# A change to a kernel

A Trainium2 kernel in raw Bass. Each change is traced through the code before it is run; then its result is given, and at the end why.

## The inputs

The reference program's inputs, by name, type and shape:

~~~text
x: float32 [64, 64, 128]
ctx_1024: float32 [64, 64, 128]
mask_BxSx1_ff1: float32 [64, 64, 1]
mask_BxSx1024_bf0: bool [64, 64, 128]
mask_Bx1xSxS2_if1: int32 [64, 1, 64, 64]
mask_Bx1xSxS2_ik0: int32 [64, 1, 64, 64]
L0_xattn_content_bias: float32 [16, 64]
L0_xattn_position_bias: float32 [16, 64]
L0_xattn_Wq: float32 [128, 1024]
L0_xattn_Wk: float32 [128, 1024]
L0_xattn_Wv: float32 [128, 1024]
L0_xattn_Wr: float32 [128, 1024]
L0_xattn_Wo: float32 [1024, 128]
L0_xattn_ln1_g: float32 [128]
L0_xattn_ln1_b: float32 [128]
L0_xattn_W1: float32 [128, 512]
L0_xattn_b1: float32 [512]
L0_xattn_W2: float32 [512, 128]
L0_xattn_b2: float32 [128]
L0_xattn_ln2_g: float32 [128]
L0_xattn_ln2_b: float32 [128]
L1_xattn_msa_Wv: float32 [8, 8]
L1_xattn_msa_Wk: float32 [8, 8]
L1_xattn_msa_Wq: float32 [8, 8]
L1_xattn_msa_Wo: float32 [128, 128]
L1_xattn_msa_bo: float32 [128]
L1_xattn_ca_Wv: float32 [8, 8]
L1_xattn_ca_Wk: float32 [8, 8]
L1_xattn_ca_Wq: float32 [8, 8]
L1_xattn_ca_Wo: float32 [128, 128]
L1_xattn_ca_bo: float32 [128]
L1_xattn_ff_W1: float32 [512, 128]
L1_xattn_ff_b1: float32 [512]
L1_xattn_ff_W2: float32 [128, 512]
L1_xattn_ff_b2: float32 [128]
L1_xattn_ln1_g: float32 [128]
L1_xattn_ln1_b: float32 [128]
L1_xattn_ln2_g: float32 [128]
L1_xattn_ln2_b: float32 [128]
L1_xattn_ln3_g: float32 [128]
L1_xattn_ln3_b: float32 [128]
L2_xattn_Wt: float32 [128, 128]
L2_xattn_bt: float32 [128]
L2_xattn_Wv: float32 [128, 128]
L2_xattn_bv: float32 [128]
L2_xattn_Wg: float32 [128, 256]
L2_xattn_bg: float32 [128]
L2_xattn_gamma: float32 [128]
L2_xattn_beta: float32 [128]
L3_xattn_sa_ln_g: float32 [128]
L3_xattn_sa_ln_b: float32 [128]
L3_xattn_sa_in_w: float32 [384, 128]
L3_xattn_sa_in_b: float32 [384]
L3_xattn_sa_out_w: float32 [128, 128]
L3_xattn_sa_out_b: float32 [128]
L3_xattn_ca_q_ln_g: float32 [128]
L3_xattn_ca_q_ln_b: float32 [128]
L3_xattn_ca_kv_ln_g: float32 [128]
L3_xattn_ca_kv_ln_b: float32 [128]
L3_xattn_ca_in_w: float32 [384, 128]
L3_xattn_ca_in_b: float32 [384]
L3_xattn_ca_out_w: float32 [128, 128]
L3_xattn_ca_out_b: float32 [128]
L3_xattn_moe_ln_g: float32 [128]
L3_xattn_moe_ln_b: float32 [128]
L3_xattn_router_w: float32 [8, 128]
L3_xattn_router_b: float32 [8]
L3_xattn_e_fc1_w: float32 [8, 512, 128]
L3_xattn_e_fc1_b: float32 [8, 512]
L3_xattn_e_fc2_w: float32 [8, 128, 512]
L3_xattn_e_fc2_b: float32 [8, 128]
~~~

## The kernel

This version passes the check below. Parts that the changes do not touch are left out, as marked.

~~~python
from contextlib import ExitStack
import numpy as np
import concourse.bass as bass
from concourse import mybir
F32 = mybir.dt.float32
BF16 = mybir.dt.bfloat16
U8 = mybir.dt.uint8
I32 = mybir.dt.int32
U32 = mybir.dt.uint32
ALU = mybir.AluOpType
ACT = mybir.ActivationFunctionType
AX = mybir.AxisListType
P = 128
S = 64
D = 128
H = 16
KL = 128
DK = 64
HD = D // H
# ... lines 20 to 35 left out
def wait(e, sem, value):
    if not (isinstance(value, int) and value <= 0):
        e.wait_ge(sem, value)
def wait_alone(e, sem, value):
    wait(e, sem, value)
    e.nop(nofuse=True)
def opening(k):
    return isinstance(k, int) and k == -1
def walk(e, units, step):
    step(-1, 0, True, False, False)
    step(-1, 1, True, True, False)
    with e.Fori(0, units // 2 - 1) as k:
        step(k, 0, True, True, True)
# ... lines 49 to 54 stand in the diff
    NQ = NT // QT
    ctx = ExitStack()
    with ctx:
        def sb(name, shape, dt=F32):
            return ctx.enter_context(nc.sbuf_tensor("sb_" + name, shape, dt))
        sems = {}
        def sem(name):
            if name not in sems:
                sems[name] = ctx.enter_context(nc.semaphore("is_" + name))
            return sems[name]
        PS = ctx.enter_context(nc.psum_tensor("PS", [P, 8, 512], F32))
        X = sb("X", [P, NT, D])
        cols = sb("cols", [P, NCOLS])
        rows = sb("rows", [P, len(ROWS), D])
        ident = sb("ident", [P, P])
        twice = sb("twice", [S, P], BF16)
        token_mask = sb("token_mask", [P, NT])
# ... lines 72 to 92 left out
        def carve(shape, start=None):
            if start is not None:
# ... lines 95 to 106 left out
        loads = [(cols[:, :], a["cols"]), (rows[:, :, :], a["rows"].partition_broadcast(P)),
                 (ident[:, :], a["ident"]), (token_mask[:, :], a["token_mask"]),
# ... lines 109 to 111 left out
                 (X[:, :, :], a["x"].rearrange("(t b) s d -> (b s) t d", b=2))]
# ... lines 113 to 155 left out
        def l0_sync(e, c):
# ... lines 157 to 185 left out
            def step(k, u, head, front, back):
                n = 2 * k + u
                if head and opening(k):
                    load_tokens(k, u, n + 2)
                if front:
                    shift_relative(n + 1)
                if head and not opening(k):
                    load_tokens(k, u, n + 2)
            walk(e, NT, step)
        def l0_pool(e, c):
            e.memset(half_power[:, :], -0.5)
            e.wait_ge(sem("params_loaded"), 16 * len(loads))
            for i in range(2):
                e.tensor_copy(twice[:, S * i:S * i + S], ident[0:S, 0:S])
            meet(e, 0)
            e.memset(rel_sb[:, :, 0:1], 0.0).then_inc(sem("l0_rel_pad"), 1)
            def step(k, u, head, front, back):
                if head:
                    m = 2 * k + u + 2
                    e.wait_ge(sem(f"l0_mask_loaded{u}"), 16 * (k + 2))
                    wait_alone(e, sem("l0_rows_done"), 4 * (m - 1))
                    e.tensor_scalar(mask_bias[:, u], mask8[:, u], MASKED, None, ALU.mult)\
                        .then_inc(sem("l0_mask_ready"), 1)
            walk(e, NT, step)
        def l0_tensor(e, c):
# ... lines 211 to 237 left out
            def step(k, u, head, front, back):
# ... lines 239 to 257 left out
                def transpose_probs(b):
                    e.wait_ge(sem("l0_probs_ready"), 2 * n + b + 1)
                    for g in range(2):
                        o = drained(2 * b + g)
                        for i in range(4):
                            ins = e.transpose(o[:, i * P:i * P + P], probs[:, u, b, 4 * g + i], ident[:, :])
# ... lines 264 to 287 left out
                if front:
                    e.wait_ge(sem("l0_projections_drained"), use_qk(m, 3) + 1)
                    e.wait_ge(sem("l0_mask_ready"), m + 1)
                    for g in range(4):
# ... lines 292 to 296 left out
                        e.matmul(o.rearrange("p (i k) -> p i k", i=4), twice[:, :],
                                 mask_bias[:, v, b].unsqueeze(1).to_broadcast([S, 4, KL]),
# ... lines 299 to 304 left out
            def transpose_kv(k, u, m):
                e.wait_ge(sem(f"l0_kv_loaded{u}"), 32 * (k + 2))
                wait(e, sem("l0_projections_drained"), use_head(m) - 1)
                for b in range(2):
                    ins = e.transpose(PS[:, u, b * P:b * P + P], kv_tok[:, u, b], ident[:, :])
                ins.then_inc(sem("l0_projected"), 1)
            walk(e, NT, step)
        def l0_vector(e, c):
            e.wait_ge(sem("l0_weights_loaded"), 16 * len(l0_loads))
            e.tensor_copy(pb_wide, pbT.unsqueeze(2).to_broadcast([DK, H, P])).then_inc(sem("l0_pb_wide"), 1)
# ... lines 315 to 336 left out
            def step(k, u, head, front, back):
# ... lines 338 to 342 left out
                def normalise(b):
                    e.wait_ge(sem("l0_exp_done"), 2 * n + b + 1)
                    e.reciprocal(row_inv[:, u, b], row_sum[:, u, b]).then_inc(sem("l0_inv_ready"), 1)
                    e.wait_ge(sem("l0_inv_ready"), 2 * n + b + 1)
                    e.tensor_tensor(probs[:, u, b], probs[:, u, b],
                                    row_inv[:, u, b].unsqueeze(2).to_broadcast([P, 8, KL]), ALU.mult)\
                        .then_inc(sem("l0_probs_ready"), 1)
                if front:
                    wait(e, sem("l0_rel_written"), 32 * m)
                    for g in range(4):
# ... lines 353 to 355 left out
                        e.tensor_tensor(rel_sb[:, 4 * g:4 * g + 4, 1:KL + 1],
                                        PS[:, (shift + g) % 2].rearrange("p (i k) -> p i k", i=4),
                                        rel_bias[:, 4 * g:4 * g + 4], ALU.add)\
# ... lines 359 to 363 left out
                if front:
                    wait(e, sem("l0_scores_done"), 4 * m)
                    for g in range(4):
                        e.wait_ge(sem("l0_projected"), use_qk(m, g) + 1)
                        e.tensor_tensor(qkT[:, :, 4 * g:4 * g + 4].rearrange("p b i q -> p i b q"),
                                        PS[:, (shift + g) % 2].rearrange("p (i b q) -> p i b q", i=4, b=2),
                                        key_bias[:, 4 * g:4 * g + 4].unsqueeze(2).unsqueeze(3)
                                        .to_broadcast([P, 4, 2, S]), ALU.add)\
                            .then_inc(sem("l0_projections_drained"), 1)
                if back:
                    e.wait_ge(sem("l0_out_done"), n + 1)
                    xn = X[:, bass.ds(n, 1)].rearrange("p a d -> p (a d)")
                    e.tensor_tensor(xn, xn, PS[:, 2 + u, 0:D], ALU.add).then_inc(sem("l0_out_added"), 1)
                if front:
                    e.wait_ge(sem("l0_rel_read"), 32 * m + 32)
                    for g in range(4):
                        b = g // 2
                        wait_alone(e, sem("l0_scores_done"), 4 * m + g + 1)
                        for i in range(4):
                            hp = 4 * (g % 2) + i
                            ins = e.tensor_tensor_reduce(probs[:, v, b, hp], PS[:, 4 + g, i * KL:i * KL + KL],
                                                         rel_shifted[:, b, hp], 1.0, LOWEST, ALU.add, ALU.max,
                                                         row_max[:, v, b, hp:hp + 1])
                        ins.then_inc(sem("l0_rows_done"), 1)
                        if g % 2:
                            e.wait_ge(sem("l0_rows_done"), 4 * m + g + 1)
                            e.tensor_scalar(neg_max[:, v, b], row_max[:, v, b], -SCALE0, None, ALU.mult)\
# ... lines 391 to 393 left out
            walk(e, NT, step)
        def l0_scalar(e, c):
            meet(e, 0)
            def step(k, u, head, front, back):
                n = 2 * k + u
                if back:
                    for b in range(2):
                        for g in range(2):
                            j = 2 * b + g
                            e.wait_ge(sem("l0_context_done"), 8 * n + j + 1)
                            if j == 0:
                                wait(e, sem("l0_context_done"), 8 * n)
                            e.activation(probsT[:, b, 512 * g:512 * g + 512], PS[:, 2 + (u + j) % 2], ACT.Copy)\
                                .then_inc(sem("l0_context_drained"), 1)
                    wait(e, sem("l0_out_done"), n)
                    for g in range(2):
                        for b in range(2):
                            j = 4 + 2 * g + b
                            e.wait_ge(sem("l0_context_done"), 8 * n + j + 1)
                            e.activation(pkvT[:, 8 * g:8 * g + 8, S * b:S * b + S],
                                         PS[:, 2 + (u + j) % 2].rearrange("p (h q) -> p h q", h=8), ACT.Copy)\
                                .then_inc(sem("l0_context_drained"), 1)
                if front:
                    m, v = n + 1, 1 - u
                    for b in range(2):
                        e.wait_ge(sem("l0_max_ready"), 2 * m + b + 1)
                        for hp in range(8):
                            ins = e.activation(probs[:, v, b, hp], probs[:, v, b, hp], ACT.Exp,
                                               bias=neg_max[:, v, b, hp:hp + 1], scale=SCALE0,
                                               accum_out=row_sum[:, v, b, hp:hp + 1])
                        ins.then_inc(sem("l0_exp_done"), 1)
            walk(e, NT, step)
        y_tok = carve((2, D), 0)
        c_tok = carve((2, D))
        c_norm = carve((2, D))
# ... lines 429 to 441 left out
        v_ones = sb("v_ones", [P, 2, 2, H, HD + 1])
        att_probs = carve((2, 2, 8, S))
        att_max = carve((2, 2, 8))
        att_probsT = carve((2, 4, P))
        den_inv = carve((2, 8))
        att_ctx = carve((2, 8, HD))
        att_ctxT = carve((2, 2, S))[0:S]
        mask_int = ctx.enter_context(nc.sbuf_tensor("mask_int", [S, 2, 2, S], I32))
        att_mask = ctx.enter_context(nc.sbuf_tensor("att_mask", [S, 2, 2, S], BF16))
        SCALE1, SCALE3 = float(D) ** -0.5, float(HD) ** -0.5
        ATT = [
            dict(name="msa", i=0, g="ln02_g", b="ln02_b", token_mask=True, mask="mask1", mi=0, cross=None,
                 bias="msa_bo", scale=SCALE1),
            dict(name="ca1", i=1, g="ln11_g", b="ln11_b", token_mask=False, mask="mask2", mi=1, cross=0,
                 bias="ca1_bo", scale=SCALE1),
            dict(name="sa", i=2, pre=("sa_g", "sa_b"), mask=None, cross=None, bias="sa_bo", scale=SCALE3,
                 qkb=("sa_bq", "sa_bk"), vb="sa_bv"),
            dict(name="ca", i=3, pre=("caq_g", "caq_b"), mask=None, cross=1, cnorm=("cakv_g", "cakv_b"),
                 bias="ca_bo", scale=SCALE3, qkb=("ca_bq", "ca_bk"), vb="ca_bv"),
        ]
        def tile(t):
# ... lines 463 to 469 stand in the diff
                        wait_alone(e, sem("att_c_normed"), m - 1)
                    else:
                        wait_alone(e, sem("att_transposed"), c["i"] * NT + m - 1)
                    e.dma_start(c_tok[:, u], ctx_in[bass.ds(2 * m, 2)].rearrange("b s d -> (b s) d"))\
                        .then_inc(sem(f"att_c_loaded{u}"), 16)
                if head and masked:
                    wait_alone(e, sem("att_mask_ready"), c["mi"] * NT + m - 1)
                    e.dma_start(mask_int[:, u], a[masked][bass.ds(2 * m, 2)].rearrange("b s k -> s b k"))\
                        .then_inc(sem(f"att_mask_loaded{u}"), 16)
            walk(e, NT, step)
# ... lines 480 to 486 stand in the diff
                    e.wait_ge(sem("att_qk_kept"), m + 1)
                    wait(e, sem("att_scores_done"), 2 * (m - 1))
                    e.tensor_tensor(k_masked[:, v], k_sb[:, v].rearrange("p (b k) -> p b k", b=2).unsqueeze(2)
                                    .to_broadcast([P, 2, 4, S]),
                                    col("place").unsqueeze(1).unsqueeze(3).to_broadcast([P, 2, 4, S]), ALU.mult)\
                        .then_inc(sem("att_k_masked"), 1)
                if head:
                    m = base + n + 2
                    parts = 2 if norm_cross else 1
                    wait_alone(e, sem("att_moments"), m + 1)
                    e.tensor_scalar(var_eps[:, u, 0:parts], moments[:, u, 0:parts, 1], EPS, None, ALU.add)\
# ... lines 498 to 501 left out
                    if c["mask"]:
                        mm = c["mi"] * NT + n + 2
                        kk = (c["mi"] * NT) // 2 + k
                        e.wait_ge(sem(f"att_mask_loaded{u}"), 16 * (kk + 2))
                        wait_alone(e, sem("att_scores_done"), 2 * (m - 1))
                        e.tensor_scalar(att_mask[:, u], mask_int[:, u], 0.0, MASKED, ALU.is_equal, ALU.mult)\
                            .then_inc(sem("att_mask_ready"), 1)
                    e.wait_ge(sem("att_normed"), m + 1)
                    xn = tile(n + 2)
                    e.tensor_tensor(xn, xn if "pre" in c else y_tok[:, u], row(c["bias"]), ALU.add)\
                        .then_inc(sem("att_base_ready"), 1)
            walk(e, NT, step)
        def att_tensor(e, c):
            base = c["i"] * NT
# ... lines 516 to 522 stand in the diff
                    e.wait_ge(sem("att_T_kept"), m + 1)
                    wait(e, sem("att_qk_kept"), m)
                    wait(e, sem("att_v_ready"), m)
                    src = yT if cross is None else cT
                    e.matmul(PS[:, 1, 0:P], wq, yT[:, v], start=True, stop=True)
                    e.matmul(PS[:, 1, P:2 * P], wk, src[:, v], start=True, stop=True)
                    for b in range(2):
                        for half in range(2):
# ... lines 531 to 536 stand in the diff
                        for i in range(4):
# ... lines 538 to 543 stand in the diff
                    if c["mask"]:
                        e.wait_ge(sem("att_mask_ready"), m - base + c["mi"] * NT + 1)
                    for b in range(2):
                        wait(e, sem("att_shifted"), 2 * m + b - 1)
                        o = PS[:, 2 + b]
                        if c["mask"]:
                            e.matmul(o.rearrange("p (i k) -> p i k", i=8), twice[:, :],
                                     att_mask[:, v, b].unsqueeze(1).to_broadcast([S, 8, S]),
# ... lines 552 to 556 left out
                        ins.then_inc(sem("att_scores_done"), 1)
                if back:
                    e.wait_ge(sem("att_probsT_kept"), 2 * n + 2)
                    wait(e, sem("att_ctx_ready"), n)
                    for b in range(2):
                        for i in range(4):
                            for gg in range(2):
                                h = 4 * (2 * (i // 2) + gg) + 2 * (i % 2)
                                ins = e.matmul(PS[S * gg:S * gg + S, 6, (4 * b + i) * 18:(4 * b + i) * 18 + 18],
# ... lines 566 to 596 stand in the diff
            if c["i"] == 0:
                e.memset(v_ones[:, :], 0.0).then_inc(sem("att_v_zeroed"), 1)
                e.wait_ge(sem("att_v_zeroed"), 1)
                for u in range(2):
                    for half in range(2):
# ... lines 602 to 608 stand in the diff
                    e.bn_stats(y_stats[:, u], tile(m - base)).then_inc(sem("att_stats"), 1)
                    wait_alone(e, sem("att_stats"), m + 1)
                    ins = e.bn_aggr(moments[:, u, 0], y_stats[:, u])
                    if norm_cross:
                        e.wait_ge(sem(f"att_c_loaded{u}"), 16 * (cross * NT // 2 + k + 2))
                        e.bn_stats(c_stats[:, u], c_tok[:, u]).then_inc(sem("att_c_stats"), 1)
                        wait_alone(e, sem("att_c_stats"), m - base + 1)
                        ins = e.bn_aggr(moments[:, u, 1], c_stats[:, u])
                    ins.then_inc(sem("att_moments"), 1)
                if front:
                    m, v = n + 1, 1 - u
                    e.wait_ge(sem("att_qk_kept"), m + 1)
                    wait(e, sem("att_scores_done"), 2 * (m - 1))
                    e.tensor_tensor(q_masked[:, v], q_sb[:, v].rearrange("p (b q) -> p b q", b=2).unsqueeze(2)
                                    .to_broadcast([P, 2, 4, S]),
                                    col("group").unsqueeze(1).unsqueeze(3).to_broadcast([P, 2, 4, S]), ALU.mult)\
                        .then_inc(sem("att_q_masked"), 1)
                    if cross == 0:
                        e.tensor_reduce(pooled[:, bass.ds(2 * (m - base), 2)],
                                        cT[:, v].rearrange("p (b s) -> p b s", b=2), AX.X, ALU.add)
                    e.wait_ge(sem("att_projected"), m + 1)
                    wait(e, sem("att_pv_done"), m - 1)
                    for half in range(2):
                        r = slice(S * half, S * half + S)
                        to = v_ones[r, v].rearrange("p b (h two) w -> p (b h) two w", two=2)[:, :, half, 0:HD]
                        of = PS[r, 1, 2 * P:4 * P].rearrange("p (n two w) -> p n two w", two=2, w=HD)[:, :, half]
                        if "vb" in c:
                            for b in range(2):
                                vb = row(c["vb"])[r].rearrange("p (h two w) -> p h two w", two=2, w=HD)[:, :, half]
                                ins = e.tensor_tensor(to[:, 8 * b:8 * b + 8], of[:, 8 * b:8 * b + 8], vb, ALU.add)
# ... lines 639 to 660 stand in the diff
                    e.wait_ge(sem("att_inv_std"), m + 1)
                    wait(e, sem("att_transposed"), m - 1)
                    wait(e, sem("att_base_ready"), m - 1)
                    if "pre" in c:
                        if norm_cross:
                            e.tensor_scalar(c_norm[:, u], c_tok[:, u], moments[:, u, 1, 0:1], inv_std[:, u, 1:2],
                                            ALU.subtract, ALU.mult).then_inc(sem("att_c_normed"), 1)
                        e.tensor_scalar(y_tok[:, u], tile(m - base), mean, inv_std[:, u, 0:1],
                                        ALU.subtract, ALU.mult).then_inc(sem("att_normed"), 1)
                    else:
                        e.scalar_tensor_tensor(norm_a, tile(m - base), mean, row(c["g"]), ALU.subtract, ALU.mult)\
                            .then_inc(sem("att_scaled"), 1)
                        e.wait_ge(sem("att_scaled"), m + 1)
                        to = norm_b if c["token_mask"] else y_tok[:, u]
                        ins = e.scalar_tensor_tensor(to, norm_a, inv_std[:, u, 0:1], row(c["b"]), ALU.mult, ALU.add)
                        if c["token_mask"]:
                            ins.then_inc(sem("att_biased"), 1)
# ... lines 678 to 693 stand in the diff
                    e.wait_ge(sem("att_projected"), m + 1)
                    wait(e, sem("att_q_masked"), m - 1)
                    wait(e, sem("att_k_masked"), m - 1)
                    for i, (to, of) in enumerate(((q_sb, PS[:, 1, 0:P]), (k_sb, PS[:, 1, P:2 * P]))):
                        if "qkb" in c:
                            ins = e.activation(to[:, v], of, ACT.Identity, bias=col(c["qkb"][i]))
# ... lines 700 to 716 stand in the diff
                    if cross == 0:
                        wait(e, sem("att_v_ready"), n + 1)
                    for i, (to, of, gb) in enumerate(((yT, PS[:, 0, 0:P], c.get("pre")),
                                                      (cT, PS[:, 0, P:2 * P], c.get("cnorm")))[:1 if cross is None else 2]):
                        if gb:
                            ins = e.activation(to[:, u], of, ACT.Identity, bias=col(gb[1]), scale=col(gb[0]))
# ... lines 723 to 735 stand in the diff
        q_moments = carve((2, QT, 2))
        q_var_eps = carve((2, QT))
        q_inv_std = carve((2, QT))
        qn_a = carve((QT, D))
        qn_b = carve((QT, D))
        quad_end = taken[0]
        def tiles(m):
            return X[:, bass.ds(QT * m, QT)]
        def quad_norm_pool(e, base, k, u):
            m = base + 2 * k + u + 2
            wait_alone(e, sem("quad_moments"), m + 1)
            e.tensor_scalar(q_var_eps[:, u], q_moments[:, u, :, 1], EPS, None, ALU.add).then_inc(sem("quad_var_eps"), 1)
# ... lines 748 to 750 left out
        def quad_moments_vector(e, base, k, u):
            m = base + 2 * k + u + 2
            for t in range(QT):
                ins = e.bn_stats(q_stats[:, u, t], X[:, bass.ds(QT * (m - base) + t, 1)].rearrange("p a d -> p (a d)"))
# ... lines 755 to 759 left out
        def quad_norm_vector(e, base, k, u, gb, masked, done_before):
            m = base + 2 * k + u + 2
            e.wait_ge(sem("quad_inv_std"), m + 1)
            wait(e, sem("quad_transposed"), m - 1)
            if done_before is not None:
                wait(e, done_before, m - 1)
            one = lambda t: X[:, bass.ds(QT * (m - base) + t, 1)].rearrange("p a d -> p (a d)")
            if gb is None:
                for t in range(QT):
                    ins = e.tensor_scalar(q_tok[:, u, t], one(t), q_moments[:, u, t, 0:1], q_inv_std[:, u, t:t + 1],
                                          ALU.subtract, ALU.mult)
                ins.then_inc(sem("quad_normed"), 1)
                return
            for t in range(QT):
                ins = e.scalar_tensor_tensor(qn_a[:, t], one(t), q_moments[:, u, t, 0:1], row(gb[0]),
                                             ALU.subtract, ALU.mult)
            ins.then_inc(sem("quad_scaled"), 1)
            e.wait_ge(sem("quad_scaled"), m + 1)
            for t in range(QT):
                ins = e.scalar_tensor_tensor(qn_b[:, t] if masked else q_tok[:, u, t], qn_a[:, t],
                                             q_inv_std[:, u, t:t + 1], row(gb[1]), ALU.mult, ALU.add)
            if masked:
                ins.then_inc(sem("quad_shifted"), 1)
                e.wait_ge(sem("quad_shifted"), m + 1)
                ins = e.tensor_tensor(q_tok[:, u], qn_b, token_mask[:, bass.ds(QT * (m - base), QT)].unsqueeze(2)
                                      .to_broadcast([P, QT, D]), ALU.mult)
            ins.then_inc(sem("quad_normed"), 1)
        def quad_transpose_tensor(e, base, k, u):
            m = base + 2 * k + u + 2
            e.wait_ge(sem("quad_normed"), m + 1)
            wait(e, sem("quad_T_kept"), m)
            for t in range(QT):
                ins = e.transpose(PS[:, 0, P * t:P * t + P], q_tok[:, u, t], ident[:, :])
            ins.then_inc(sem("quad_transposed"), 1)
        def quad_keep_scalar(e, base, k, u, gb=None):
            m = base + 2 * k + u + 2
            e.wait_ge(sem("quad_transposed"), m + 1)
            if gb:
                ins = e.activation(qT[:, u], PS[:, 0], ACT.Identity, bias=col(gb[1]), scale=col(gb[0]))
            else:
                ins = e.activation(qT[:, u], PS[:, 0], ACT.Copy)
# ... lines 801 to 804 left out
        def ff_pool(e, c):
            def step(k, u, head, front, back):
                if head:
                    m = 2 * k + u + 2
                    quad_norm_pool(e, c["q"] * NQ, k, u)
                    e.wait_ge(sem("quad_normed"), c["q"] * NQ + m + 1)
                    e.tensor_tensor(tiles(m), q_tok[:, u], row(c["b2"]).unsqueeze(1).to_broadcast([P, QT, D]), ALU.add)\
                        .then_inc(sem("ff_base_ready"), 1)
            walk(e, NQ, step)
        def ff_tensor(e, c):
            def step(k, u, head, front, back):
                n = c["i"] * NQ + 2 * k + u
                if front:
                    m, v = n + 1, 1 - u
                    e.wait_ge(sem("quad_T_kept"), (c["q"] - c["i"]) * NQ + m + 1)
                    for f in range(FC):
                        wait(e, sem("ff_h_ready"), FC * (m - 1) + f + 1)
                        e.matmul(PS[:, 1 + f], c["w1"][:, P * f:P * f + P], qT[:, v], start=True, stop=True)\
                            .then_inc(sem("ff_h_done"), 1)
                if back:
                    e.wait_ge(sem("ff_h_ready"), FC * n + FC)
                    wait(e, sem("ff_added"), n)
                    for t in range(QT):
                        for f in range(FC):
                            ins = e.matmul(PS[:, 5 + u, D * t:D * t + D], ff_h[:, u, f, P * t:P * t + P], c["w2"][:, f],
                                           start=(f == 0), stop=(f == FC - 1))
                    ins.then_inc(sem("ff_out_done"), 1)
                if head:
                    quad_transpose_tensor(e, c["q"] * NQ, k, u)
            walk(e, NQ, step)
        def ff_vector(e, c):
            base = c["q"] * NQ
            def step(k, u, head, front, back):
                n = c["i"] * NQ + 2 * k + u
                if head:
                    quad_moments_vector(e, base, k, u)
                    quad_norm_vector(e, base, k, u, c["norm"], c["masked"], sem("ff_base_ready"))
                if back:
                    e.wait_ge(sem("ff_out_done"), n + 1)
                    e.wait_ge(sem("ff_base_ready"), n + 1)
                    xs = tiles(n - c["i"] * NQ)
                    e.tensor_tensor(xs, xs, PS[:, 5 + u].rearrange("p (t d) -> p t d", t=QT), ALU.add)\
                        .then_inc(sem("ff_added"), 1)
            walk(e, NQ, step)
        def ff_scalar(e, c):
            def step(k, u, head, front, back):
                n = c["i"] * NQ + 2 * k + u
                if front:
                    m, v = n + 1, 1 - u
                    wait(e, sem("ff_out_done"), m - 1)
                    for f in range(FC):
                        e.wait_ge(sem("ff_h_done"), FC * m + f + 1)
                        e.activation(ff_h[:, v, f], PS[:, 1 + f], ACT.Relu, bias=col(c["b1"])[:, f:f + 1])\
                            .then_inc(sem("ff_h_ready"), 1)
                if head:
                    wait(e, sem("ff_h_done"), FC * (n + 1))
                    quad_keep_scalar(e, c["q"] * NQ, k, u)
            walk(e, NQ, step)
# ... lines 863 to 882 left out
        def l2_pool(e, c):
            def step(k, u, head, front, back):
                n = 2 * k + u
                if head:
                    quad_norm_pool(e, LQ * NQ, k, u)
                if back:
                    wait_alone(e, sem("l2_f_moments"), n + 1)
                    e.tensor_scalar(f_var_eps, f_moments[:, :, 1], EPS, None, ALU.add).then_inc(sem("l2_f_var_eps"), 1)
                    wait_alone(e, sem("l2_f_var_eps"), n + 1)
                    e.tensor_tensor(f_inv_std, f_var_eps, half_power[:, :], ALU.pow).then_inc(sem("l2_f_inv_std"), 1)
            walk(e, NQ, step)
        def l2_tensor(e, c):
# ... lines 895 to 898 left out
            def step(k, u, head, front, back):
                n = 2 * k + u
                if front:
                    m, v = n + 1, 1 - u
                    e.wait_ge(sem("quad_T_kept"), LQ * NQ + m + 1)
                    wait(e, sem("l2_tp_ready"), m)
                    e.matmul(PS[:, 1], w_l2[:, 0], qT[:, v], start=True, stop=True).then_inc(sem("l2_tp_done"), 1)
                    e.wait_ge(sem("l2_tp_ready"), m + 1)
                    wait(e, sem("l2_gate_summed"), m)
                    e.matmul(PS[:, 3], w_l2[:, 2], tp[:, v], start=True, stop=True).then_inc(sem("l2_gate_done"), 1)
                    e.wait_ge(sem("l2_tv_ready"), m + 1)
                    wait(e, sem("l2_agree_shifted"), m)
                    e.matmul(PS[:, 2], ones, tv.rearrange("p b s -> p (b s)"), start=True, stop=True)\
                        .then_inc(sem("l2_agree_done"), 1)
                if back:
                    e.wait_ge(sem("l2_fused"), n + 1)
                    wait(e, sem("l2_f_scaled"), n)
                    for t in range(QT):
                        ins = e.transpose(PS[:, 4, P * t:P * t + P], fused[:, u, P * t:P * t + P], ident[:, :])
                    ins.then_inc(sem("l2_f_transposed"), 1)
                if head:
                    quad_transpose_tensor(e, LQ * NQ, k, u)
            walk(e, NQ, step)
        def l2_vector(e, c):
            e.memset(ones, 1.0).then_inc(sem("l2_ones"), 1)
            e.tensor_scalar(neg_bg, col("bg"), -1.0, None, ALU.mult).then_inc(sem("l2_neg_bg"), 1)
            e.wait_ge(sem("l2_vis_kept"), 2)
            chain = [0]
            def step(k, u, head, front, back):
# ... lines 928 to 930 left out
                if front:
                    m, v = n + 1, 1 - u
                    wide = lambda x: x.unsqueeze(2).to_broadcast([P, NBU, S])
# ... lines 934 to 936 left out
                    e.tensor_tensor(tv, tp[:, v].rearrange("p (b s) -> p b s", b=NBU), of_unit(vis), ALU.mult)\
# ... lines 938 to 940 left out
                    e.tensor_reduce(l2_max, agree, AX.X, ALU.max).then_inc(sem("l2_max_ready"), 1)
                    e.wait_ge(sem("l2_max_ready"), m + 1)
                    e.tensor_tensor(weight, agree, wide(l2_max), ALU.subtract).then_inc(sem("l2_agree_shifted"), 1)
                    e.wait_ge(sem("l2_exp_done"), m + 1)
                    e.tensor_reduce(l2_sum, weight, AX.X, ALU.add).then_inc(sem("l2_sum_ready"), 1)
                    e.wait_ge(sem("l2_sum_ready"), m + 1)
                    e.reciprocal(l2_inv, l2_sum).then_inc(sem("l2_inv_ready"), 1)
                    e.wait_ge(sem("l2_inv_ready"), m + 1)
                    e.tensor_tensor(weight, weight, wide(l2_inv), ALU.mult).then_inc(sem("l2_weight_ready"), 1)
                    e.wait_ge(sem("l2_weight_ready"), m + 1)
                    e.tensor_tensor(part, weight, of_unit(vis_gate), ALU.mult).then_inc(sem("l2_part_ready"), 1)
                    e.tensor_tensor(wv, weight, of_unit(vis), ALU.mult).then_inc(sem("l2_wv_ready"), 1)
                    e.wait_ge(sem("l2_part_ready"), m + 1)
                    e.wait_ge(sem("l2_gate_done"), m + 1)
                    e.tensor_tensor(gate, part, PS[:, 3].rearrange("p (b s) -> p b s", b=NBU), ALU.add)\
                        .then_inc(sem("l2_gate_summed"), 1)
                    e.wait_ge(sem("l2_gate_exp"), m + 1)
                    e.tensor_scalar(part, gate, 1.0, None, ALU.add).then_inc(sem("l2_gate_den"), 1)
                    e.wait_ge(sem("l2_gate_den"), m + 1)
                    e.reciprocal(tv, part).then_inc(sem("l2_gate_ready"), 1)
                    e.wait_ge(sem("l2_gate_ready"), m + 1)
                    e.wait_ge(sem("l2_wv_ready"), m + 1)
                    e.tensor_tensor(part, tv, wv, ALU.mult).then_inc(sem("l2_gated"), 1)
                    e.wait_ge(sem("l2_gated"), m + 1)
                    wait(e, sem("l2_f_transposed"), m - 1)
                    e.tensor_tensor(fused[:, v].rearrange("p (b s) -> p b s", b=NBU), part,
                                    qT[:, v].rearrange("p (b s) -> p b s", b=NBU), ALU.add)\
# ... lines 968 to 979 left out
                if back:
                    e.wait_ge(sem("l2_f_moments"), n + 1)
                    for t in range(QT):
                        ins = e.scalar_tensor_tensor(qn_b[:, t], PS[:, 4, P * t:P * t + P], f_moments[:, t, 0:1],
                                                     row("l2_g"), ALU.subtract, ALU.mult)
# ... lines 985 to 991 left out
        def l2_scalar(e, c):
            e.wait_ge(sem("l2_vis_done"), 1)
            e.activation(vis, PS[:, 5, 0:NB], ACT.Identity, bias=col("bv"), scale=1.0 / S).then_inc(sem("l2_vis_kept"), 1)
            e.wait_ge(sem("l2_vis_done"), 2)
            e.activation(vis_gate, PS[:, 5, 128:128 + NB], ACT.Copy).then_inc(sem("l2_vis_kept"), 1)
            e.wait_ge(sem("l2_neg_bg"), 1)
            def step(k, u, head, front, back):
                n = 2 * k + u
                if front:
                    m, v = n + 1, 1 - u
                    e.wait_ge(sem("l2_tp_done"), m + 1)
                    wait(e, sem("l2_gate_done"), m - 1)
                    wait(e, sem("l2_tv_ready"), m - 1)
                    e.activation(tp[:, v], PS[:, 1], ACT.Identity, bias=col("bt")).then_inc(sem("l2_tp_ready"), 1)
                    e.wait_ge(sem("l2_agree_shifted"), m + 1)
                    e.activation(weight, weight, ACT.Exp, scale=2.0).then_inc(sem("l2_exp_done"), 1)
                    e.wait_ge(sem("l2_gate_summed"), m + 1)
                    e.activation(gate, gate, ACT.Exp, scale=-1.0, bias=neg_bg).then_inc(sem("l2_gate_exp"), 1)
                if head:
                    wait(e, sem("l2_tp_done"), n + 1)
                    wait(e, sem("l2_fused"), n + 1)
                    quad_keep_scalar(e, LQ * NQ, k, u)
# ... lines 1014 to 1028 left out
            def step(k, u, head, front, back):
                if head:
                    quad_norm_pool(e, MQ * NQ, k, u)
# ... lines 1032 to 1076 left out
        def moe_vector(e, c):
            def step(k, u, head, front, back):
# ... lines 1079 to 1082 left out
                if front:
# ... lines 1084 to 1094 left out
                    e.tensor_tensor(gap, top[:, :, 1], top[:, :, 0], ALU.subtract).then_inc(sem("moe_gap_ready"), 1)
# ... lines 1096 to 1101 left out
                    e.tensor_scalar(gap_den, gap_exp, 1.0, None, ALU.add).then_inc(sem("moe_den_ready"), 1)
# ... lines 1103 to 1108 left out
                    e.reciprocal(gates[:, 0], gap_den).then_inc(sem("moe_gate0_ready"), 1)
                    e.wait_ge(sem("moe_gate0_ready"), m + 1)
                    e.tensor_tensor(gates[:, 1], gap_exp, gates[:, 0], ALU.mult).then_inc(sem("moe_gate1_ready"), 1)
# ... lines 1112 to 1117 left out
                    e.tensor_tensor(mix[:, v], hit[:, 0], hit[:, 1], ALU.add).then_inc(sem("moe_mix_ready"), 1)
# ... lines 1119 to 1137 left out
        def moe_scalar(e, c):
            def step(k, u, head, front, back):
                n = 2 * k + u
                m, v = n + 1, 1 - u
                if front:
                    e.wait_ge(sem("moe_gap_ready"), m + 1)
                    wait(e, sem("moe_gate1_ready"), m)
                    e.activation(gap_exp, gap, ACT.Exp).then_inc(sem("moe_gap_exp"), 1)
                for x in range(NE):
                    if back:
                        if x:
                            wait(e, sem("moe_down_done"), n * NE + x - 1)
                        for f in range(FC):
                            e.wait_ge(sem("moe_h_done"), (n * NE + x) * FC + f + 1)
                            e.activation(e_h[:, x % 2, f], PS[:, 2 + f], ACT.Gelu,
                                         bias=col("e_b1")[:, FC * x + f:FC * x + f + 1]).then_inc(sem("moe_h_ready"), 1)
                    if front and x == 1:
                        e.wait_ge(sem("moe_mixT_done"), m + 1)
                        wait(e, sem("moe_biases_done"), m)
                        e.activation(mixT.rearrange("p t c -> p (t c)"), PS[0:NE, 1], ACT.Copy)\
                            .then_inc(sem("moe_mixT_kept"), 1)
                    if head and x == 7:
                        wait(e, sem("moe_h_done"), (n + 1) * NE * FC)
                        quad_keep_scalar(e, MQ * NQ, k, u, ("moe_g", "moe_b"))
            walk(e, NQ, step)
        def moe_sync(e, c):
            def step(k, u, head, front, back):
                n = 2 * k + u
                if back:
                    wait_alone(e, sem("moe_added"), (n + 1) * NE)
                    e.dma_start(out[bass.ds(NBU * n, NBU)].rearrange("(t b) s d -> (b s) t d", b=2), tiles(n))\
                        .then_inc(sem(f"out_written{u}"), 16)
# ... lines 1170 to 1181 left out
        def _(e):
# ... lines 1183 to 1189 left out
            else:
                e.dma_start(out.rearrange("(t b) s d -> (b s) t d", b=2), X[:, :, :]).then_inc(sem("out_written"), 16)
# ... lines 1192 to 1293 left out
~~~

## The check

Each version is built for the chip and then run in the instruction-level simulator with its race detector on. The run must end, and the outputs must be finite and agree with the reference within bounds. A version can fail by a data race, a semaphore race, a deadlock, NaN or inf, wrong values, a read of memory that it has not written, or a refusal by the build. The simulator fills memory that was never written with NaN and refuses most reads of bytes that still belong to an earlier tile. The race detector takes semaphore waits and drains, with what follows from them, as order. Queue order serves between TensorE's matmuls and transposes, except in the row-tile case below; on another engine it does not order a compute instruction's write after an earlier compute instruction's read, whatever the distance. It also counts as data races, when nothing orders them, two engines on one PSUM bank and 32-partition quadrant, reads included; two matmuls from different row tiles of one tiling mode into one bank and quadrant; and two Pool instructions in which different Q7 cores both read or both write the same 16 partitions, the cores being counted from each operand's start partition. A wait on an engine's compute instruction covers its earlier compute instructions. Most reads of SBUF or PSUM bytes last written under another tensor's name are refused, padding included.

## Change 1, to the kernel above

~~~diff
--- before.py
+++ after.py
@@ -49,6 +49,17 @@
         step(k, 1, True, True, True)
     step(units // 2 - 1, 0, False, True, True)
     step(units // 2 - 1, 1, False, False, True)
+def walk_late(e, units, step):
+    step(-1, 0, True, False, False, False)
+    step(-1, 1, True, True, False, False)
+    step(0, 0, True, True, True, False)
+    step(0, 1, True, True, True, True)
+    with e.Fori(1, units // 2 - 1) as k:
+        step(k, 0, True, True, True, True)
+        step(k, 1, True, True, True, True)
+    step(units // 2 - 1, 0, False, True, True, True)
+    step(units // 2 - 1, 1, False, False, True, True)
+    step(units // 2, 0, False, False, False, True)
 def build(nc, a, out, phases=None):
     NB = a["x"].shape[0]
     NT = NB * S // P
@@ -463,7 +474,7 @@
             return X[:, bass.ds(t, 1)].rearrange("p a d -> p (a d)")
         def att_sync(e, c):
             cross, masked = c["cross"], c["mask"]
-            def step(k, u, head, front, back):
+            def step(k, u, head, front, back, late=False):
                 m = 2 * k + u + 2
                 if head and cross is not None:
                     if "cnorm" in c:
@@ -480,7 +491,7 @@
         def att_pool(e, c):
             base = c["i"] * NT
             norm_cross = "cnorm" in c
-            def step(k, u, head, front, back):
+            def step(k, u, head, front, back, late=False):
                 n = 2 * k + u
                 if front:
                     m, v = base + n + 1, 1 - u
@@ -516,7 +527,7 @@
             cross, norm_cross = c["cross"], "cnorm" in c
             wq, wk, wv = (w_att[c["name"]][:, i] for i in range(3))
             wo = w_out[c["name"]]
-            def step(k, u, head, front, back):
+            def step(k, u, head, front, back, late=False):
                 n = base + 2 * k + u
                 if front:
                     m, v = n + 1, 1 - u
@@ -531,6 +542,12 @@
                             ins = e.matmul(PS[S * half:S * half + S, 1, (2 + b) * P:(3 + b) * P],
                                            src[:, v, S * b:S * b + S], wv, start=True, stop=True)
                     ins.then_inc(sem("att_projected"), 1)
+                if late:
+                    e.wait_ge(sem("att_ctx_ready"), n)
+                    wait_alone(e, sem("att_added"), n - 1)
+                    for b in range(2):
+                        ins = e.transpose(PS[0:S, 7, P * b:P * b + P], att_ctx[:, b], ident[:, :])
+                    ins.then_inc(sem("att_ctxT_done"), 1)
                 if back:
                     for b in range(2):
                         e.wait_ge(sem("att_exp_done"), 2 * n + b + 1)
@@ -538,6 +555,24 @@
                             ins = e.transpose(PS[:, 4 + b, i * P:i * P + P], att_probs[:, u, b, 2 * i:2 * i + 2],
                                               ident[:, :])
                         ins.then_inc(sem("att_probsT_done"), 1)
+                if late:
+                    e.wait_ge(sem("att_ctxT_kept"), n)
+                    for gg in range(2):
+                        ins = e.matmul(PS[:, 7, 2 * P:3 * P], att_ctxT[:, gg], wo[:, gg], start=(gg == 0),
+                                       stop=(gg == 1))
+                    ins.then_inc(sem("att_out_done"), 1)
+                if head:
+                    e.wait_ge(sem("att_normed"), n + 3)
+                    wait(e, sem("att_T_kept"), n + 2)
+                    ins = e.transpose(PS[:, 0, 0:P], y_tok[:, u], ident[:, :])
+                    if cross is not None:
+                        if norm_cross:
+                            e.wait_ge(sem("att_c_normed"), n - base + 3)
+                            ins = e.transpose(PS[:, 0, P:2 * P], c_norm[:, u], ident[:, :])
+                        else:
+                            e.wait_ge(sem(f"att_c_loaded{u}"), 16 * (cross * NT // 2 + k + 2))
+                            ins = e.transpose(PS[:, 0, P:2 * P], c_tok[:, u], ident[:, :])
+                    ins.then_inc(sem("att_transposed"), 1)
                 if front:
                     e.wait_ge(sem("att_q_masked"), m + 1)
                     e.wait_ge(sem("att_k_masked"), m + 1)
@@ -566,31 +601,7 @@
                                                att_probsT[:, b, i, S * gg:S * gg + S], v_ones[:, u, b, h:h + 2],
                                                start=True, stop=True, skip_group_check=True)
                     ins.then_inc(sem("att_pv_done"), 1)
-                if back:
-                    e.wait_ge(sem("att_ctx_ready"), n + 1)
-                    wait_alone(e, sem("att_added"), n)
-                    for b in range(2):
-                        ins = e.transpose(PS[0:S, 7, P * b:P * b + P], att_ctx[:, b], ident[:, :])
-                    ins.then_inc(sem("att_ctxT_done"), 1)
-                if head:
-                    e.wait_ge(sem("att_normed"), n + 3)
-                    wait(e, sem("att_T_kept"), n + 2)
-                    ins = e.transpose(PS[:, 0, 0:P], y_tok[:, u], ident[:, :])
-                    if cross is not None:
-                        if norm_cross:
-                            e.wait_ge(sem("att_c_normed"), n - base + 3)
-                            ins = e.transpose(PS[:, 0, P:2 * P], c_norm[:, u], ident[:, :])
-                        else:
-                            e.wait_ge(sem(f"att_c_loaded{u}"), 16 * (cross * NT // 2 + k + 2))
-                            ins = e.transpose(PS[:, 0, P:2 * P], c_tok[:, u], ident[:, :])
-                    ins.then_inc(sem("att_transposed"), 1)
-                if back:
-                    e.wait_ge(sem("att_ctxT_kept"), n + 1)
-                    for gg in range(2):
-                        ins = e.matmul(PS[:, 7, 2 * P:3 * P], att_ctxT[:, gg], wo[:, gg], start=(gg == 0),
-                                       stop=(gg == 1))
-                    ins.then_inc(sem("att_out_done"), 1)
-            walk(e, NT, step)
+            walk_late(e, NT, step)
         def att_vector(e, c):
             base = c["i"] * NT
             cross, norm_cross = c["cross"], "cnorm" in c
@@ -602,7 +613,7 @@
                         e.memset(v_ones[S * half:S * half + S, u].rearrange("p b (h two) w -> p (b h) two w", two=2)
                                  [:, :, half, HD:HD + 1], 1.0).then_inc(sem("att_v_zeroed"), 1)
                 e.wait_ge(sem("att_v_zeroed"), 5)
-            def step(k, u, head, front, back):
+            def step(k, u, head, front, back, late=False):
                 n = base + 2 * k + u
                 if head:
                     m = n + 2
@@ -639,22 +650,6 @@
                         else:
                             ins = e.tensor_copy(to, of)
                     ins.then_inc(sem("att_v_ready"), 1)
-                if front:
-                    for b in range(2):
-                        s3 = PS[:, 2 + b].rearrange("p (i k) -> p i k", i=8)
-                        e.wait_ge(sem("att_scores_done"), 2 * m + b + 1)
-                        e.tensor_reduce(att_max[:, v, b], s3, AX.X, ALU.max).then_inc(sem("att_max_ready"), 1)
-                        e.wait_ge(sem("att_max_ready"), 2 * m + b + 1)
-                        e.tensor_tensor(att_probs[:, v, b], s3, att_max[:, v, b].unsqueeze(2)
-                                        .to_broadcast([P, 8, S]), ALU.subtract).then_inc(sem("att_shifted"), 1)
-                if back:
-                    e.wait_ge(sem("att_pv_done"), n + 1)
-                    pv = PS[:, 6, 0:16 * (HD + 1)].rearrange("p (b i w) -> p b i w", b=2, w=HD + 1)
-                    e.reciprocal(den_inv, pv[:, :, :, HD]).then_inc(sem("att_den_ready"), 1)
-                    e.wait_ge(sem("att_den_ready"), n + 1)
-                    wait(e, sem("att_ctxT_done"), n)
-                    e.tensor_tensor(att_ctx, pv[:, :, :, 0:HD], den_inv.unsqueeze(3).to_broadcast([P, 2, 8, HD]),
-                                    ALU.mult).then_inc(sem("att_ctx_ready"), 1)
                 if head:
                     m = n + 2
                     mean = moments[:, u, 0, 0:1]
@@ -678,16 +673,32 @@
                             e.wait_ge(sem("att_biased"), m + 1)
                             ins = e.tensor_scalar(y_tok[:, u], norm_b, token_mask[:, bass.ds(m - base, 1)], None, ALU.mult)
                         ins.then_inc(sem("att_normed"), 1)
-                if back:
-                    e.wait_ge(sem("att_out_done"), n + 1)
-                    e.wait_ge(sem("att_base_ready"), n + 1)
-                    e.tensor_tensor(tile(n - base), tile(n - base), PS[:, 7, 2 * P:3 * P], ALU.add)\
+                if late:
+                    e.wait_ge(sem("att_out_done"), n)
+                    e.wait_ge(sem("att_base_ready"), n)
+                    e.tensor_tensor(tile(n - base - 1), tile(n - base - 1), PS[:, 7, 2 * P:3 * P], ALU.add)\
                         .then_inc(sem("att_added"), 1)
-            walk(e, NT, step)
+                if front:
+                    for b in range(2):
+                        s3 = PS[:, 2 + b].rearrange("p (i k) -> p i k", i=8)
+                        e.wait_ge(sem("att_scores_done"), 2 * m + b + 1)
+                        e.tensor_reduce(att_max[:, v, b], s3, AX.X, ALU.max).then_inc(sem("att_max_ready"), 1)
+                        e.wait_ge(sem("att_max_ready"), 2 * m + b + 1)
+                        e.tensor_tensor(att_probs[:, v, b], s3, att_max[:, v, b].unsqueeze(2)
+                                        .to_broadcast([P, 8, S]), ALU.subtract).then_inc(sem("att_shifted"), 1)
+                if back:
+                    e.wait_ge(sem("att_pv_done"), n + 1)
+                    pv = PS[:, 6, 0:16 * (HD + 1)].rearrange("p (b i w) -> p b i w", b=2, w=HD + 1)
+                    e.reciprocal(den_inv, pv[:, :, :, HD]).then_inc(sem("att_den_ready"), 1)
+                    e.wait_ge(sem("att_den_ready"), n + 1)
+                    wait(e, sem("att_ctxT_done"), n)
+                    e.tensor_tensor(att_ctx, pv[:, :, :, 0:HD], den_inv.unsqueeze(3).to_broadcast([P, 2, 8, HD]),
+                                    ALU.mult).then_inc(sem("att_ctx_ready"), 1)
+            walk_late(e, NT, step)
         def att_scalar(e, c):
             base = c["i"] * NT
             cross = c["cross"]
-            def step(k, u, head, front, back):
+            def step(k, u, head, front, back, late=False):
                 n = base + 2 * k + u
                 if front:
                     m, v = n + 1, 1 - u
@@ -700,17 +711,18 @@
                         else:
                             ins = e.activation(to[:, v], of, ACT.Copy)
                     ins.then_inc(sem("att_qk_kept"), 1)
+                if late:
+                    e.wait_ge(sem("att_ctxT_done"), n)
+                    wait(e, sem("att_out_done"), n - 1)
+                    e.activation(att_ctxT.rearrange("p g b q -> p b g q"),
+                                 PS[0:S, 7, 0:2 * P].rearrange("p (b g q) -> p b g q", b=2, g=2), ACT.Copy)\
+                        .then_inc(sem("att_ctxT_kept"), 1)
                 if back:
                     wait(e, sem("att_pv_done"), n)
                     for b in range(2):
                         e.wait_ge(sem("att_probsT_done"), 2 * n + b + 1)
                         e.activation(att_probsT[:, b].rearrange("p i q -> p (i q)"), PS[:, 4 + b], ACT.Copy)\
                             .then_inc(sem("att_probsT_kept"), 1)
-                if front:
-                    for b in range(2):
-                        e.wait_ge(sem("att_shifted"), 2 * m + b + 1)
-                        e.activation(att_probs[:, v, b], att_probs[:, v, b], ACT.Exp, scale=c["scale"])\
-                            .then_inc(sem("att_exp_done"), 1)
                 if head:
                     e.wait_ge(sem("att_transposed"), n + 3)
                     wait(e, sem("att_projected"), n + 1)
@@ -723,13 +735,12 @@
                         else:
                             ins = e.activation(to[:, u], of, ACT.Copy)
                     ins.then_inc(sem("att_T_kept"), 1)
-                if back:
-                    e.wait_ge(sem("att_ctxT_done"), n + 1)
-                    wait(e, sem("att_out_done"), n)
-                    e.activation(att_ctxT.rearrange("p g b q -> p b g q"),
-                                 PS[0:S, 7, 0:2 * P].rearrange("p (b g q) -> p b g q", b=2, g=2), ACT.Copy)\
-                        .then_inc(sem("att_ctxT_kept"), 1)
-            walk(e, NT, step)
+                if front:
+                    for b in range(2):
+                        e.wait_ge(sem("att_shifted"), 2 * m + b + 1)
+                        e.activation(att_probs[:, v, b], att_probs[:, v, b], ACT.Exp, scale=c["scale"])\
+                            .then_inc(sem("att_exp_done"), 1)
+            walk_late(e, NT, step)
         q_tok = carve((2, QT, D), 0)
         qT = carve((2, QT * P))
         q_stats = carve((2, QT, 6))
~~~

### Trace

1. Hunks in order.
 - `walk_late`: new walker with a sixth argument, two unrolled trips, `Fori(1, units // 2 - 1)`, and one extra step at `k = units // 2`.
 - `att_sync`, `att_pool`: `step` gains `late=False`; both still use `walk`.
 - `att_tensor`: context transpose and output matmul (bank 7, `att_ctxT_done`, `att_out_done`) move to a `late` part for unit n-1. The head transposes (bank 0) move ahead of the scores.
 - `att_vector`: the max/shift block (banks 2 and 3, `att_max_ready`, `att_shifted`) and the den/ctx block (bank 6) move below the head normalisation. The residual add becomes `late` on `tile(n - base - 1)`.
 - `att_scalar`: the context copy becomes `late`, ahead of the probsT copies; Exp moves behind the head copies.

2. Does `walk_late` cover every unit once? Heads run at n = -2, -1, 0, 1, then 2 to NT-3, so NT heads. Fronts run at n = -1 to NT-2 and backs at n = 0 to NT-1. Late runs at n = 1 (step (0,1)) to n = NT (step (NT/2, 0)), serving units 0 to NT-1. The counts match `walk` in `att_sync` and `att_pool`. The flag default keeps the five-argument calls legal.

3. Bank 7 with late shifted by one. At late step n the tensor engine waits `att_ctx_ready` n, then `wait_alone(e, sem("att_added"), n - 1)`, which covers the vector read of unit n-2's output. It then transposes into columns 0 to 255. The scalar engine waits `att_ctxT_done` n and `att_out_done` n-1 before rewriting `att_ctxT`. The output matmul waits `att_ctxT_kept` n, so the scalar read has finished. The vector add waits `att_out_done` n. At n = 1, base 0, the waits for 0 fall away as intended. The two output matmuls are adjacent in bank 7, so no other `start` clears written bits between them, and the PSUM page's accumulation rule is kept. Closed.

4. `att_ctx` has one buffer. The vector back at step n waits `wait(e, sem("att_ctxT_done"), n)`, that is, unit n-1's transposes, which tensor issued earlier in the same step. For `den_inv`, `att_pv_done` n+1 follows tensor's `wait(e, sem("att_ctx_ready"), n)`. Closed.

5. Tensor queue order in step n: projections, ctxT (n-1), probsT (n), output (n-1), head transposes (n+2), scores (n+1), PV (n). The new head wait `att_normed` n+3 needs vector's norm in step n. Before that norm vector waits only on qk, projection, pv (n-1) and pool results, which tensor has issued by then. The scalar engine reaches probsT before its head copy, which waits for tensor's head. The engine order by itself has no cycle, provided the moved blocks wait for the unit they serve.

6. Do the moved blocks still see their own `m`? The old vector `step` has this sequence:
 - head: `m = n + 2`;
 - front: `m, v = n + 1, 1 - u`, then v_ones;
 - front: max/shift, with m = n+1;
 - back;
 - head: `m = n + 2` again, before the norm.

 In the new text max/shift stands after the second head block. That block still begins `m = n + 2` then `mean = moments[:, u, 0, 0:1]`. The late block assigns no `m`. The moved block opens `if front:` / `for b in range(2):` and goes straight to `s3 = PS[:, 2 + b]...` and `e.wait_ge(sem("att_scores_done"), 2 * m + b + 1)`. It does not set `m` again. Wherever head and front are both true, `m` is n+2 rather than n+1, while `v` keeps 1-u.

7. First trips, "msa", base = 0. Step (-1,0): n = -2, head only, m = 0; the norm is done for unit 0. Step (-1,1): n = -1, head and front true. The first head block sets m = 1; front sets m = 0, v = 0, and q_masked and v_ready serve unit 0. The second head block sets m = 1, and the norm serves unit 1. Max/shift then waits `att_scores_done` >= 2*1+0+1 = 3.

8. Can the count reach 3? Tensor at step (-1,1) has m = n+1 = 0. Its head does not assign `m`: it uses `n + 3` and `n + 2`. Its scores for b = 0 and 1 wait `att_shifted` on -1 and 0, which `wait` skips, and they raise `att_scores_done` to 2. The third increment belongs to unit 1's scores in step (0,0). Ahead of these in tensor's queue stands the back part of step (0,0), n = 0, with `e.wait_ge(sem("att_exp_done"), 1)`.

9. Who raises `att_exp_done` to 1? The scalar front of step (-1,1), after `e.wait_ge(sem("att_shifted"), 2 * m + b + 1)`. Scalar's head block also lies in front of it now, but assigns no `m`; it writes `n + 3` and `n + 1`. So m = 0 and the wait is for 1. `att_shifted` is raised only by the vector block that is waiting for scores 3. Vector waits on tensor, tensor on scalar, and scalar on vector. No other printed line increments any of the three.

10. Could tensor pass the exp wait by a count left earlier? "msa" has i = 0, and these three semaphores are incremented only in the att functions, so they start at 0. Could `head` be false there? `step(-1, 1, True, True, False, False)` makes head and front both true. The cycle is closed on every schedule.

11. Remaining places. The next phase's `bn_stats` of tile NT-1 follows the last add. `walk(e, NQ, step)` with QT = 4 (from the 512-wide `qT` against P = 128) makes NT at least 8. That read therefore comes after tensor's step (0,1) wait on `att_added` and vector's own wait on `att_out_done`. `y_tok[:, u]` is rewritten after `att_transposed` m-1 and `att_base_ready` m-1, as before. Neither gives a fault ahead of the stall. The den/ctx block uses `n`, not `m`, so it is unharmed.

12. Weighing: the stale `m` in vector's max/shift block is a certain fault, met in the first attention phase at step (-1,1). No race found comes before it. The forecast is a hang, with vector waiting on `att_scores_done` 3, tensor on `att_exp_done` 1 and scalar on `att_shifted` 1.

Verdict before the run: it deadlocks (chance of passing: 3 in 100).

### Result

The version deadlocked.

~~~text
DeadlockException: Deadlock detected!
simulate(): machine quiescent with 32 timeline(s) still parked — deadlock:
  core 0 I-1974: parked on SemWait { wait: SyncWait { sync_type: semaphore, id: 161, ant_name: Some("is_att_exp_done"), wait_mode: sem_ge_imm, wait_value: Some(1), wait_reg: None }, receive_overhead_ns: 29 }
  core 0 I-224: parked on SemWait { wait: SyncWait { sync_type: semaphore, id: 114, ant_name: Some("is_att_mask_ready"), wait_mode: sem_ge_reg, wait_value: None, wait_reg: Some("SP_tmp_221") }, receive_overhead_ns: 0 }
  core 0 I-5542: parked on SemWait { wait: SyncWait { sync_type: semaphore, id: 133, ant_name: Some("is_att_scores_done"), wait_mode: sem_ge_imm, wait_value: Some(3), wait_reg: None }, receive_overhead_ns: 7 }
[cut]
~~~

## Trying a fix

Steps 6 to 9 found it: `is_att_exp_done` parked at 1 is the tensor wait, and `is_att_scores_done` parked at 3 is the vector wait made with the stale `m`. The moved `front` block must set `m = n + 1` itself. The message is cut after `is_att_mask_ready`.

~~~diff
--- before.py
+++ after.py
@@ -680,4 +680,5 @@
                         .then_inc(sem("att_added"), 1)
                 if front:
+                    m = n + 1
                     for b in range(2):
                         s3 = PS[:, 2 + b].rearrange("p (i k) -> p i k", i=8)
~~~

With `m = n + 1`, step (-1,1) waits for `att_scores_done` 1 and 2, which the scores of unit 0 supply, and `att_shifted` then releases Exp. `v` is already right, and the tensor and scalar heads assign no `m`. The remaining risk is a race hidden by the early stall, in the late use of bank 7 or at a phase boundary. The printed waits close those, so a pass is likely. Chance of passing: 88 in 100.

The patched version passed the check.

The run confirms the count: with `m = n + 1` the version passes, though it was not run on a chip. The patch cures the fault and adds no ordering, giving up no part of the change. Two wordings of the try need correcting. The cut follows the `is_att_scores_done` line, not `is_att_mask_ready`. The block "must set" `m` is too strong: naming the second head block's value differently would also serve. No other printed moved block reads a stale `m`.

## Why change 1 failed

A step function's local holds whatever was assigned last in program order, and a wait computed from it asks for that unit's count; the rule is plain Python's. Before the change, max/shift stood ahead of the second head block, so the front's assignment was still in force. A chip would hang too (not run): the Trainium skill's page on debugging hangs lists unsatisfiable semaphore waits as a cause.

The trace in hindsight. The forecast was right, and by the real cause. Step 6 decided it, and steps 7 to 9 followed it to the three waits. The message prints the vector and tensor waits; the scalar wait for 1 is confirmed only by the code. Step 5's "waits only on" list is incomplete: before the norm vector also waits on `att_scores_done`, `att_transposed` and, with `cnorm`, the `att_c_loaded` DMA. Tensor issued the first two in earlier steps, so the step's conclusion stands. Step 11's "next phase" argument rested on phase order in left-out lines, and fits an attention phase; the quad phases reach their tiles by other waits. The patched version's pass settles, for the simulator, the doubts of steps 3, 4, 5 and 11 about bank 7, `att_ctx`, queue order and `y_tok`; none was named as a second fault. It settles nothing about the chip.

To carry over. When a block is moved within a step function, check which assignment last sets each local it reads at the new place; here `m` was reused for two units, and a wait computed from it asked for a later unit's increment.
